# A change to a kernel

A Trainium2 kernel in raw Bass for eight cores. Each change is traced through the code before it is run; then its result is given, and at the end why.

## The inputs

From the reference program:

~~~python
kernel_name = 'mk_adj_preln_d1_adj_r2_b5b278'
_drawn_inputs = setup_inputs
def setup_inputs(seed: int=0):
    np.random.seed(seed)
    _w = jnp.asarray
    def _rec_inputs():
        import jax
        import jax.numpy as jnp
        _gk = jax.random.key(seed)
        x = -0.0001538 + 1 * jax.random.normal(jax.random.fold_in(_gk, 1), (8, 1024, 384), jnp.float32)
        _a = jax.random.bernoulli(jax.random.fold_in(_gk, 2), 0.00195312, (8, 1024, 1024))
        _af = _a.astype(jnp.float32)
        _af = _af * jax.random.uniform(jax.random.fold_in(_gk, 3), (8, 1024, 1024), jnp.float32, 0.05, 0.999992)
        adj = _af
        return (x, adj)
    x, adj = _rec_inputs()
    def _L0_gnn_setup():
        import jax, jax.numpy as jnp
        import numpy as np
        B, N, D, H = (8, 512, 384, 12)
        HD = D // H
        def _split_heads(x):
            b, n, _ = x.shape
            return x.reshape(b, n, H, HD).transpose(0, 2, 1, 3)
        key = jax.random.key(seed)
        ks = jax.random.split(key, 10)
        input_graph = jax.random.normal(ks[0], (B, N, D), dtype=jnp.float32)
        u = jax.random.uniform(ks[1], (B, N, N), dtype=jnp.float32)
        keep = jax.random.uniform(ks[2], (B, N, N)) < 0.15
        adj = jnp.where(keep, u, 0.0)
        s = 1.0 / np.sqrt(D)
        Wq = jax.random.normal(ks[3], (D, D), dtype=jnp.float32) * s
        bq = jnp.zeros((D,), dtype=jnp.float32)
        Wk = jax.random.normal(ks[4], (D, D), dtype=jnp.float32) * s
        bk = jnp.zeros((D,), dtype=jnp.float32)
        Wv = jax.random.normal(ks[5], (D, D), dtype=jnp.float32) * s
        bv = jnp.zeros((D,), dtype=jnp.float32)
        beta = jnp.asarray(0.1, dtype=jnp.float32)
        return {'input_graph': input_graph, 'adj': adj, 'Wq': Wq, 'bq': bq, 'Wk': Wk, 'bk': bk, 'Wv': Wv, 'bv': bv, 'beta': beta}
    _L0_gnn_all = _L0_gnn_setup()
    _L0_gnn_in = {k: v for k, v in _L0_gnn_all.items() if k in ('Wq', 'bq', 'Wk', 'bk', 'Wv', 'bv', 'beta')}
    del _L0_gnn_all
    return {'x': x, 'adj': adj, 'L0_gnn_Wq': _L0_gnn_in['Wq'], 'L0_gnn_bq': _L0_gnn_in['bq'], 'L0_gnn_Wk': _L0_gnn_in['Wk'], 'L0_gnn_bk': _L0_gnn_in['bk'], 'L0_gnn_Wv': _L0_gnn_in['Wv'], 'L0_gnn_bv': _L0_gnn_in['bv'], 'L0_gnn_beta': _L0_gnn_in['beta']}
def setup_inputs(seed=0):
    import zlib
    import numpy as np
    out = dict(_drawn_inputs(seed))
    spreads = {'L0_gnn_bq': (0.0, 0.776), 'L0_gnn_bk': (0.0, 0.8), 'L0_gnn_bv': (0.0, 0.1)}
    factors = {}
    for name, (base, spread) in spreads.items():
        noise = np.random.default_rng([zlib.crc32(name.encode()), seed]).standard_normal(out[name].shape)
        drawn = base * np.exp(spread * noise) if base else spread * noise
        out[name] = jnp.asarray(drawn.astype(out[name].dtype))
    for name, factor in factors.items():
        out[name] = (out[name] * factor).astype(out[name].dtype)
    return out
~~~

## The kernel

This version passes the check below.

~~~python
import math
from contextlib import ExitStack
import concourse.bass as bass
from concourse import mybir
B, N, D, H = 8, 1024, 384, 12
HD = D // H
P = 128
NT = N // P
KC = D // P
GH = P // HD
NG = H // GH
CW = 512
NHALF = N // CW
TPH = CW // P
EPS = 1e-5
SCALE = 1.0 / math.sqrt(HD)
MASKED = 9.0e15
BIG = 3.0e38
TERMS = ((0, 0), (1, 0), (0, 1))
SK = len(TERMS) * HD
PAIR = 2
PAIRS = NT // PAIR
S_SLOTS = 2
P_SLOTS = 4
T_SLOTS = 2 * GH
UNITS = H * NT
PAIR_UNITS = PAIR * H
GROUP_UNITS = PAIR * GH
GROUPS = UNITS // GROUP_UNITS
BLOCKS = 2 * KC * NHALF
K_BLOCKS = KC * NHALF
LAST_UNITS = UNITS - GROUP_UNITS
ROUND = 4
ROUNDS = UNITS // ROUND
WEIGH_FROM = 3
BLOCKED = GROUPS - 2
BATCHES = ((0, NG), (NG, 2 * NG), (2 * NG, 3 * NG), (3 * NG, BLOCKED))
RELAYED = 16 * GH * GH
T_BANKS = 3
K0, K1, Q0, Q1 = range(4)
BLOCK_ORDER = ((K0, 0), (Q0, 0), (K0, 1), (Q0, 1), (K1, 0), (K1, 1), (K0, 2), (K1, 2), (Q0, 2),
               (Q1, 0), (Q1, 1), (Q1, 2))
FIRST_OF_HALF1 = BLOCK_ORDER.index((K1, 0))
TURN_DURING = BLOCK_ORDER.index((Q0, 1))
LOW_LAST = (0, 2, 1)
FIRST_TILES = 2
W_PIECES = ((0, 1), (1, KC))
ADD_FROM = (0, 0, 0, 1, 1, len(BATCHES))
LATE_V = 2
EARLY_BLOCKS = BLOCKS - KC
STD_TILES = ((0, 2), (2, TPH), (TPH, NT))
WARM_UP = 12
WARM_AFTER = (0, 7)
X_TILES = ((0, 1), (1, 2), (2, 3), (3, TPH), (TPH, 6), (6, NT))
DMA = 16
STACKED = DMA * len(TERMS)
DVE_MASKS = 2
def piece(c):
    return 0 if c == 0 else 1
def unit(u):
    pair, r = divmod(u, PAIR_UNITS)
    h, s = divmod(r, PAIR)
    if u >= LAST_UNITS:
        s, j = divmod(u - LAST_UNITS, GH)
        h = H - GH + j
    return PAIR * pair + s, h, s
def turned_to(u):
    t, h, s = unit(u)
    return (t // PAIR * H + h) % T_SLOTS, s
def visit(q):
    w = q - WEIGH_FROM
    return divmod(w, 2) if 0 <= w < 2 * (GROUPS - 1) else None
def finished(q):
    n, half = divmod(q - WEIGH_FROM, 2)
    return n if half == 1 and 0 <= n < GROUPS - 1 else None
def turned_order():
    order = []
    def turn(u, half):
        if 0 <= u < UNITS:
            order.append((u, half))
    for q in range(ROUNDS):
        u = ROUND * q
        turn(u - 3, 0)
        turn(u - 3, 1)
        turn(u - 2, 0)
        turn(u - 1, 0)
        turn(u - 2, 1)
        turn(u - 1, 1)
        turn(u, 0)
        turn(u, 1)
    for u in range(UNITS - 3, UNITS):
        turn(u, 0)
        turn(u, 1)
    banks, last, here = {}, {}, {}
    for i, turned in enumerate(order):
        b = i % T_BANKS
        banks[turned], last[turned] = b, here.get(b)
        here[b] = turned
    return banks, last
T_BANK, T_BEFORE = turned_order()
def gnn_layer_kernel(nc, x, adj, Wq, bq, Wk, bk, Wv, bv, beta, out):
    fp32, f32r = mybir.dt.float32, mybir.dt.float32r
    ALU, ACT = mybir.AluOpType, mybir.ActivationFunctionType
    x_t = x.rearrange("(t p) d -> p t d", p=P)
    ctx = ExitStack()
    with ctx:
        def sb(name, shape, where=ctx):
            return where.enter_context(nc.sbuf_tensor(name, shape, fp32))
        def bank(name, banks=1):
            return ctx.enter_context(nc.psum_tensor(name, [P, banks, CW], fp32))
        def sem(name):
            return ctx.enter_context(nc.semaphore(name))
        ident = sb("ident", [P, P])
        b_k, nbq = (sb(n, [P, KC]) for n in ("b_k", "nbq"))
        b_rows = sb("b_rows", [2 * KC, P])
        b_v = sb("b_v", [P, D])
        nbeta = sb("nbeta", [P, 1])
        stats = sb("stats", [P, NT, 6])
        mv = sb("mv", [P, NT, 2])
        veps, rstd, expo = (sb(n, [P, NT]) for n in ("veps", "rstd", "expo"))
        v = sb("v", [P, NT, D])
        adj_t = sb("adj_t", [P, N])
        mask = [sb(f"mask{i}", [P, N]) for i in range(2 * PAIR)]
        adj_early = mask[DVE_MASKS:2 * DVE_MASKS]
        nmax = [sb(f"nmax{i}", [P, PAIR, H]) for i in range(2)]
        rsum = [sb(f"rsum{i}", [P, GH, NG, PAIR]) for i in range(2)]
        rinv = sb("rinv", [P, GH, NG, PAIR])
        r_block = sb("r_block", [P, GH, NG, PAIR])
        oT = [sb(f"oT{i}", [P, PAIR, P]) for i in range(2)]
        o_sb = sb("o_sb", [P, NG, PAIR * P])
        x_res = sb("x_res", [P, NG, PAIR * GH, HD])
        x_last = x_res[:, BLOCKED % NG:].rearrange("p s b d -> p s (b d)")
        xb = sb("xb", [P, NT, D])
        ks = sb("ks", [SK, H, N])
        with ExitStack() as early:
            w_raw = [sb(f"w_raw{i}", [P, KC, D], early) for i in range(3)]
        qs = sb("qs", [SK, H, CW])
        with ExitStack() as early:
            wk = sb("wk", [P, 2, KC, D], early)
            k_stage = [sb("k_stage0", [P, 2, N], early)]
            hT0 = sb("hT0", [P, 2, KC, TPH, P], early)
            wv = sb("wv", [P, 2, KC, D], early)
            k_stage += [sb("k_stage1", [P, 2, N], early)]
            sb("unused", [P, CW], early)
            hT1 = sb("hT1", [P, 2, KC, TPH, P], early)
            wq = sb("wq", [P, 2, KC, D], early)
            k_stage += [sb("k_stage2", [P, 2, N], early)]
        q_stage = xb[:].rearrange("p t d -> p (t d)").rearrange("p (c s n) -> p c s n", s=2, c=KC)
        with ExitStack() as units:
            prob = [sb(f"prob{i}", [P, N], units) for i in range(P_SLOTS)]
            pT = [sb(f"pT{i}", [P, NT, PAIR, P], units) for i in range(T_SLOTS)]
        pT = pT[:4] + pT[-1:] + pT[4:-1]
        def stage(s, c, part):
            return k_stage[c][:, part, CW * s:CW * (s + 1)] if s < Q0 else q_stage[:, c, part]
        def h_half(part, i, half):
            return (hT0, hT1)[half][:, part, i]
        def h_tile(part, t):
            return (hT0, hT1)[t // TPH][:, part, :, t % TPH]
        ps_s = bank("ps_s", 2 * S_SLOTS)
        ps_t = [bank(f"ps_t{i}") for i in range(T_BANKS)]
        ps_o = bank("ps_o")
        ps_h = (*ps_t, ps_o)
        ps_v = (ps_o, ps_t[2])
        def kq_bank(m):
            return ps_s[:, m % 4] if m < EARLY_BLOCKS else ps_o[:, 0]
        x_ld = [sem(f"x_ld{i}") for i in range(len(X_TILES))]
        wk_ld, wq_ld = ([sem(f"{n}_ld{i}") for i in range(len(W_PIECES))] for n in ("wk", "wq"))
        wv_ld = sem("wv_ld")
        b_ld, bv_ld, beta_ld = sem("b_ld"), sem("bv_ld"), sem("beta_ld")
        b_mm, b_moved = sem("b_mm"), sem("b_moved")
        c_set = sem("c_set")
        c_neg = sem("c_neg")
        bn_done = sem("bn_done")
        mv_done = sem("mv_done")
        ve_done = sem("ve_done")
        rstd_done = sem("rstd_done")
        xn_done = sem("xn_done")
        ht_mm = sem("ht_mm")
        h_hi, h_lo = sem("h_hi"), sem("h_lo")
        wk_hi, wk_lo, wk_last_lo = sem("wk_hi"), sem("wk_lo"), sem("wk_last_lo")
        wq_hi, wq_lo = sem("wq_hi"), sem("wq_lo")
        wv_hi, wv_lo = sem("wv_hi"), sem("wv_lo")
        kq_mm = sem("kq_mm")
        kq_hi, kq_lo = sem("kq_hi"), sem("kq_lo")
        late_full, late_hi, late_lo = sem("late_full"), sem("late_hi"), sem("late_lo")
        st_k = [[sem(f"st_k{c}{j}") for j in range(GH)] for c in range(KC)]
        st_q0 = [[sem(f"st_q0{c}{j}") for j in range(GH)] for c in range(KC)]
        st_q1 = [sem(f"st_q1{j}") for j in range(GH)]
        v_mm, v_ev = sem("v_mm"), sem("v_ev")
        v_copied, v_biased = sem("v_copied"), sem("v_biased")
        adj_early_ld, adj_ld = sem("adj_early_ld"), sem("adj_ld")
        m_set = sem("m_set")
        m_part = sem("m_part")
        m_done = sem("m_done")
        qk_done = sem("qk_done")
        max_done = sem("max_done")
        exp_done = sem("exp_done")
        t_done = [sem(f"t_done{i}") for i in range(2)]
        pt_moved = [sem(f"pt_moved{i}") for i in range(2)]
        pv_done = sem("pv_done")
        ri_done = sem("ri_done")
        r_ld = sem("r_ld")
        o_done, o_scaled = sem("o_done"), sem("o_scaled")
        o_moved, ot_done, o_divided = sem("o_moved"), sem("ot_done"), sem("o_divided")
        x_added = sem("x_added")
        res_done = sem("res_done")
        last_pv_done, last_o_moved = sem("last_pv_done"), sem("last_o_moved")
        last_ot_done, last_ri_done = sem("last_ot_done"), sem("last_ri_done")
        last_res_done = sem("last_res_done")
        xr_ld, xl_ld = sem("xr_ld"), sem("xl_ld")
        out_st = sem("out_st")
        block = ctx.enter_context(nc.Block())
        def stack_q0(queue, c, j):
            for g, (_, b) in enumerate(TERMS):
                queue.dma_start(qs[HD * g:HD * (g + 1), GH * c + j, :],
                                stage(Q0, c, b)[HD * j:HD * (j + 1)]).then_inc(st_q0[c][j], DMA)
        @block.sync
        def _(sp):
            def load_x(i):
                tiles = slice(*X_TILES[i])
                sp.dma_start(xb[:, tiles, :], x_t[:, tiles, :]).then_inc(x_ld[i], DMA)
            def load_w(i, src, ld, n):
                cols = slice(P * W_PIECES[n][0], P * W_PIECES[n][1])
                sp.dma_start(w_raw[i][:, :, cols], src.rearrange("(c p) n -> p c n", p=P)[:, :, cols]).then_inc(ld, DMA)
            for i in range(4):
                load_x(i)
            load_w(0, Wk, wk_ld[0], 0)
            load_w(1, Wq, wq_ld[0], 0)
            for i, src in enumerate((bk, bq)):
                sp.dma_start(b_rows[KC * i:KC * (i + 1), :], src.rearrange("(c p) -> c p", p=P)).then_inc(b_ld, DMA)
            load_x(4)
            load_x(5)
            load_w(0, Wk, wk_ld[1], 1)
            load_w(1, Wq, wq_ld[1], 1)
            sp.dma_start(w_raw[2][:], Wv.rearrange("(c p) n -> p c n", p=P)).then_inc(wv_ld, DMA)
            sp.dma_start(nbeta[:], beta.rearrange("(o n) -> o n", o=1).to_broadcast([P, 1])).then_inc(beta_ld, DMA)
            for t in range(DVE_MASKS):
                sp.dma_start(adj_early[t][:], adj[P * t:P * (t + 1), :]).then_inc(adj_early_ld, DMA)
            sp.dma_start(b_v[:], bv.rearrange("(o n) -> o n", o=1).to_broadcast([P, D])).then_inc(bv_ld, DMA)
            def stack_k(c, j):
                for g, (a, _) in enumerate(TERMS):
                    sp.dma_start(ks[HD * g:HD * (g + 1), GH * c + j, :],
                                 k_stage[c][HD * j:HD * (j + 1), a]).then_inc(st_k[c][j], DMA)
            for c in range(KC):
                sp.wait_ge(kq_lo, BLOCK_ORDER.index((K1, c)) + 1)
                for j in range(GH):
                    stack_k(c, j)
            sp.wait_ge(kq_lo, BLOCK_ORDER.index((Q0, KC - 1)) + 1)
            for j in range(GH):
                stack_q0(sp, KC - 1, j)
            def stack_q1(j):
                for g, (_, b) in enumerate(TERMS):
                    sp.dma_start(qs[HD * g:HD * (g + 1), j::GH, :],
                                 q_stage[HD * j:HD * (j + 1), :, b]).then_inc(st_q1[j], DMA)
            def rows(a, pair):
                return a[PAIR * P * pair:PAIR * P * (pair + 1), :]
            def by_block(a, n, j):
                pair, g = divmod(n, NG)
                return rows(a, pair).rearrange("(b r) (g j d) -> g j r b d", r=HD, j=GH, d=HD)[g, j]
            def last_cols(a, first, count):
                cols = slice(first, first + count)
                return rows(a, PAIRS - 1).rearrange("(s p) d -> p s d", p=P)[:, :, cols]
            def load_x_res(i):
                if i > 0:
                    sp.wait_ge(out_st, DMA * GH * BATCHES[i - 1][1])
                for n in range(*BATCHES[i]):
                    for j in range(GH):
                        sp.dma_start(x_res[HD * j:HD * (j + 1), n % NG], by_block(x, n, j)).then_inc(xr_ld, DMA)
            def relay_sums(i):
                here = slice(0, BATCHES[i][1] - BATCHES[i][0])
                sp.wait_ge(ri_done, i + 1)
                if i > 0:
                    sp.wait_ge(o_scaled, BATCHES[i - 1][1])
                for j in range(GH):
                    for b in range(GH):
                        sp.dma_start(r_block[HD * j:HD * (j + 1), b, here],
                                     rinv[HD * b:HD * (b + 1), j, here]).then_inc(r_ld, DMA)
            def store(i):
                sp.wait_ge(res_done, i + 1)
                for n in range(*BATCHES[i]):
                    for j in range(GH):
                        sp.dma_start(by_block(out, n, j), x_res[HD * j:HD * (j + 1), n % NG]).then_inc(out_st, DMA)
            for i in range(len(BATCHES)):
                load_x_res(i)
                if i == PAIRS - 1:
                    sp.dma_start(x_last, last_cols(x, D - 2 * P, 2 * P)).then_inc(xl_ld, DMA)
                if i == 1:
                    for j in range(GH):
                        sp.wait_ge(qk_done, PAIR_UNITS + PAIR * (H - GH + j + 1))
                        if j == 0:
                            sp.wait_ge(late_lo, KC)
                        stack_q1(j)
                relay_sums(i)
                store(i)
            sp.wait_ge(x_added, 1)
            sp.dma_start(last_cols(out, D - 2 * P, P), x_last[:, :, 0:P]).then_inc(out_st, DMA)
            for s in range(PAIR):
                sp.wait_ge(last_res_done, GH * (s + 1))
                sp.dma_start(last_cols(out, D - P, P)[:, s], x_last[:, s, P:2 * P]).then_inc(out_st, DMA)
            sp.wait_ge(out_st, DMA * (GH * BLOCKED + 1 + PAIR))
        @block.gpsimd
        def _(pool):
            nc.gpsimd.memset(ident[:], 0.0).then_inc(c_set, 1)
            nc.gpsimd.memset(expo[:], -0.5).then_inc(c_set, 1)
            pool.wait_ge(c_set, 2)
            nc.gpsimd.affine_select(out=ident[:], in_=ident[:], compare_op=ALU.not_equal, fill=1.0, base=0,
                                    pattern=[[-1, P]], channel_multiplier=1).then_inc(c_set, 1)
            def load_adj(t):
                pool.dma_start(adj_t[:], adj[P * t:P * (t + 1), :]).then_inc(adj_ld, DMA)
            def invert_std(i):
                part = slice(*STD_TILES[i])
                pool.wait_ge(ve_done, i + 1)
                nc.gpsimd.tensor_tensor(rstd[:, part], veps[:, part], expo[:, part], ALU.pow).then_inc(rstd_done, 1)
            invert_std(0)
            invert_std(1)
            invert_std(2)
            pool.wait_ge(wk_hi, len(W_PIECES))
            pool.wait_ge(xn_done, NT)
            cols = slice(P * (KC - 1), P * KC)
            nc.gpsimd.tensor_tensor(wk[:, 1, :, cols].bitcast(f32r), w_raw[0][:, :, cols], wk[:, 0, :, cols],
                                    ALU.subtract).then_inc(wk_last_lo, 1)
            load_adj(DVE_MASKS)
            for c in range(KC - 1):
                pool.wait_ge(kq_lo, BLOCK_ORDER.index((Q0, c)) + 1)
                if c == 0:
                    pool.wait_ge(wk_lo, KC - 1)
                    pool.wait_ge(wk_last_lo, 1)
                    pool.wait_ge(wq_lo, KC)
                else:
                    pool.wait_ge(wv_lo, 1)
                for j in range(GH):
                    stack_q0(pool, c, j)
            def add_x(i):
                first, stop = BATCHES[i]
                pool.wait_ge(r_ld, RELAYED * (i + 1))
                for n in range(first, stop):
                    o = o_sb[:, n % NG].rearrange("p (s b d) -> p s b d", s=PAIR, d=HD)
                    pool.wait_ge(o_done, n + 1)
                    nc.gpsimd.tensor_tensor(o, o, r_block[:, :, n % NG].rearrange("p b s -> p s b").unsqueeze(3).to_broadcast([P, PAIR, GH, HD]),
                                            ALU.mult).then_inc(o_scaled, 1)
                pool.wait_ge(o_scaled, stop)
                pool.wait_ge(xr_ld, DMA * GH * stop)
                cols = x_res[:, 0:stop - first].rearrange("p g b d -> p g (b d)")
                nc.gpsimd.tensor_tensor(cols, o_sb[:, 0:stop - first], cols, ALU.add).then_inc(res_done, 1)
            def add_last_x():
                pool.wait_ge(o_divided, 1)
                pool.wait_ge(xl_ld, DMA)
                cols = x_last[:, :, 0:P]
                nc.gpsimd.tensor_tensor(cols, o_sb[:, BLOCKED % NG].rearrange("p (s n) -> p s n", s=PAIR), cols, ALU.add).then_inc(x_added, 1)
            def finish_late():
                pool.wait_ge(bv_ld, DMA)
                for t in range(NT - LATE_V, NT):
                    pool.wait_ge(v_copied, t - (NT - LATE_V) + 1)
                    nc.gpsimd.tensor_tensor(v[:, t, :], v[:, t, :], b_v[:], ALU.add).then_inc(v_biased, 1)
                for m in range(EARLY_BLOCKS, BLOCKS):
                    s, c = BLOCK_ORDER[m]
                    high, low = stage(s, c, 0), stage(s, c, 1)
                    pool.wait_ge(late_full, m - EARLY_BLOCKS + 1)
                    nc.gpsimd.tensor_copy(high.bitcast(f32r), low).then_inc(late_hi, 1)
                    pool.wait_ge(late_hi, m - EARLY_BLOCKS + 1)
                    nc.gpsimd.tensor_tensor(low.bitcast(f32r), low, high, ALU.subtract).then_inc(late_lo, 1)
            pool.wait_ge(m_done, DVE_MASKS)
            for t in range(DVE_MASKS, NT):
                m = mask[t % (2 * PAIR)]
                pool.wait_ge(adj_ld, DMA * (t - DVE_MASKS + 1))
                if t >= 2 * PAIR:
                    pool.wait_ge(max_done, PAIR_UNITS * (t // PAIR - 1))
                nc.gpsimd.tensor_scalar(m[:], adj_t[:], 0.0, MASKED, ALU.is_le, ALU.mult).then_inc(m_part, 1)
                nc.gpsimd.tensor_scalar(adj_t[:], adj_t[:], nbeta[:, 0:1], None, ALU.mult).then_inc(m_part, 1)
                pool.wait_ge(m_part, 2 * (t - DVE_MASKS) + 2)
                nc.gpsimd.tensor_tensor(m[:], m[:], adj_t[:], ALU.add).then_inc(m_done, 1)
                if t + 1 < NT:
                    pool.wait_ge(m_done, t + 1)
                    load_adj(t + 1)
                if t == DVE_MASKS:
                    finish_late()
                if t + 1 >= 2 * PAIR:
                    for i in range(ADD_FROM[t + 1 - 2 * PAIR], ADD_FROM[t + 2 - 2 * PAIR]):
                        add_x(i)
            add_last_x()
        @block.scalar
        def _(act):
            def split_wk(n):
                cols = slice(P * W_PIECES[n][0], P * W_PIECES[n][1])
                act.wait_ge(wk_ld[n], DMA)
                nc.scalar.copy(wk[:, 0, :, cols].bitcast(f32r), w_raw[0][:, :, cols]).then_inc(wk_hi, 1)
            def split_wq(n):
                cols = slice(P * W_PIECES[n][0], P * W_PIECES[n][1])
                act.wait_ge(wq_ld[n], DMA)
                nc.scalar.activation(wq[:, 0, :, cols].bitcast(f32r), w_raw[1][:, :, cols], ACT.Copy,
                                     scale=-SCALE).then_inc(wq_hi, 1)
            def split_h(t):
                act.wait_ge(ht_mm, t + 1)
                nc.scalar.activation(h_tile(0, t).bitcast(f32r),
                                     ps_h[t % 4][:, 0, 0:D].rearrange("p (c n) -> p c n", c=KC),
                                     ACT.Relu).then_inc(h_hi, 1)
            def stage_high(m):
                s, c = BLOCK_ORDER[m]
                act.wait_ge(kq_mm, m + 1)
                if m == 0:
                    act.wait_ge(b_moved, 2)
                nc.scalar.activation(stage(s, c, 0).bitcast(f32r), kq_bank(m), ACT.Identity,
                                     bias=(b_k if s < Q0 else nbq)[:, c:c + 1]).then_inc(kq_hi, 1)
            split_h(0)
            split_h(1)
            split_wk(0)
            split_h(2)
            split_h(3)
            split_wq(0)
            stage_high(0)
            split_wk(1)
            stage_high(1)
            split_wq(1)
            stage_high(2)
            for t in range(TPH, NT):
                split_h(t)
            act.wait_ge(wv_ld, DMA)
            nc.scalar.copy(wv[:, 0].bitcast(f32r), w_raw[2][:]).then_inc(wv_hi, 1)
            for m in range(3, EARLY_BLOCKS):
                stage_high(m)
            def copy_v(t):
                act.wait_ge(v_mm, t + 1)
                nc.scalar.copy(v[:, t, :], ps_v[t % 2][:, 0, 0:D]).then_inc(v_copied, 1)
            def stage_full(m):
                s, c = BLOCK_ORDER[m]
                act.wait_ge(kq_mm, m + 1)
                for j in range(GH):
                    act.wait_ge(st_q0[c][j], STACKED)
                nc.scalar.activation(stage(s, c, 1), kq_bank(m), ACT.Identity,
                                     bias=nbq[:, c:c + 1]).then_inc(late_full, 1)
            def exponentials(u):
                t, h, s = unit(u)
                pair = t // PAIR
                act.wait_ge(max_done, u + 1)
                if u % PAIR_UNITS == 0 and pair >= 2:
                    act.wait_ge(ri_done, pair - 1)
                p = prob[u % P_SLOTS]
                nc.scalar.activation(p[:], p[:], ACT.Exp, bias=nmax[pair % 2][:, s, h:h + 1], scale=-1.0,
                                     accum_out=rsum[pair % 2][:, h % GH, h // GH, s:s + 1]).then_inc(exp_done, 1)
            def move_pt(u, half):
                act.wait_ge(t_done[half], u + 1)
                if u >= 2 * GROUP_UNITS:
                    act.wait_ge(pv_done, u // GROUP_UNITS - 1)
                if u in (4, 8):
                    for j in range(GH):
                        act.wait_ge(st_k[u // 4][j], STACKED)
                slot, s = turned_to(u)
                nc.scalar.copy(pT[slot][:, TPH * half:TPH * (half + 1), s],
                               ps_t[T_BANK[u, half]][:, 0].rearrange("p (k n) -> p k n", k=TPH)).then_inc(pt_moved[half], 1)
            def move_last_o(s):
                act.wait_ge(last_pv_done, s + 1)
                nc.scalar.copy(oT[1][:, s], ps_s[:, s, 0:P]).then_inc(last_o_moved, 1)
            def move(u):
                if u >= 0:
                    move_pt(u, 1)
            for q in range(ROUNDS):
                u = ROUND * q
                exponentials(u)
                if q == 0:
                    copy_v(NT - LATE_V)
                exponentials(u + 1)
                if q == 0:
                    copy_v(NT - 1)
                if q < WEIGH_FROM:
                    stage_full(EARLY_BLOCKS + q)
                move(u - 2)
                move(u - 1)
                move(u)
                exponentials(u + 2)
                move(u + 1)
                exponentials(u + 3)
            move(UNITS - 2)
            move(UNITS - 1)
            move_last_o(0)
            move_last_o(1)
        @block.vector
        def _(dve):
            def statistics(t):
                for i, (first, _) in enumerate(X_TILES):
                    if t == first:
                        dve.wait_ge(x_ld[i], DMA)
                nc.vector.bn_stats(stats[:, t, :], xb[:, t, :]).then_inc(bn_done, 1)
            def moments(i):
                tiles, part = range(*STD_TILES[i]), slice(*STD_TILES[i])
                for t in tiles:
                    dve.wait_ge(bn_done, t + 1)
                    nc.vector.bn_aggr(mv[:, t, :], stats[:, t, :]).then_inc(mv_done, 1)
                dve.wait_ge(mv_done, part.stop)
                nc.vector.tensor_scalar(veps[:, part], mv[:, part, 1], EPS, None, ALU.add).then_inc(ve_done, 1)
            def normalise(t):
                for i, (first, _) in enumerate(STD_TILES):
                    if t == first:
                        dve.wait_ge(rstd_done, i + 1)
                nc.vector.tensor_scalar(xb[:, t, :], xb[:, t, :], mv[:, t, 0:1], rstd[:, t:t + 1],
                                        ALU.subtract, ALU.mult).then_inc(xn_done, 1)
            def split_h(t):
                dve.wait_ge(h_hi, t + 1)
                nc.vector.scalar_tensor_tensor(h_tile(1, t).bitcast(f32r),
                                               ps_h[t % 4][:, 0, 0:D].rearrange("p (c n) -> p c n", c=KC), 0.0,
                                               h_tile(0, t), ALU.max, ALU.subtract).then_inc(h_lo, 1)
            def stage_low(m):
                s, c = BLOCK_ORDER[m]
                dve.wait_ge(kq_hi, m + 1)
                nc.vector.scalar_tensor_tensor(stage(s, c, 1).bitcast(f32r), kq_bank(m),
                                               (b_k if s < Q0 else nbq)[:, c:c + 1], stage(s, c, 0),
                                               ALU.add, ALU.subtract).then_inc(kq_lo, 1)
            def split_wk(c):
                cols = slice(P * c, P * (c + 1))
                dve.wait_ge(wk_hi, piece(c) + 1)
                nc.vector.tensor_tensor(wk[:, 1, :, cols].bitcast(f32r), w_raw[0][:, :, cols], wk[:, 0, :, cols],
                                        ALU.subtract).then_inc(wk_lo, 1)
            def split_wq(c):
                cols = slice(P * c, P * (c + 1))
                dve.wait_ge(wq_hi, piece(c) + 1)
                nc.vector.scalar_tensor_tensor(wq[:, 1, :, cols].bitcast(f32r), w_raw[1][:, :, cols], -SCALE,
                                               wq[:, 0, :, cols], ALU.mult, ALU.subtract).then_inc(wq_lo, 1)
            def move_v(t):
                dve.wait_ge(v_mm, t + 1)
                nc.vector.tensor_tensor(v[:, t, :], ps_v[t % 2][:, 0, 0:D], b_v[:], ALU.add).then_inc(v_ev, 1)
            def make_mask(t):
                if t == 0:
                    dve.wait_ge(adj_early_ld, DMA * DVE_MASKS)
                nc.vector.tensor_scalar(mask[t][:], adj_early[t][:], 0.0, MASKED, ALU.is_le, ALU.mult).then_inc(m_set, 1)
                dve.wait_ge(m_set, t + 1)
                nc.vector.scalar_tensor_tensor(mask[t][:], adj_early[t][:], nbeta[:, 0:1], mask[t][:],
                                               ALU.mult, ALU.add).then_inc(m_done, 1)
            for i in range(2):
                for t in range(*STD_TILES[i]):
                    statistics(t)
                moments(i)
                if i == 0:
                    normalise(0)
                    normalise(1)
            split_h(0)
            split_h(1)
            normalise(2)
            normalise(3)
            split_wk(0)
            split_h(2)
            split_h(3)
            dve.wait_ge(b_mm, 1)
            nc.vector.tensor_copy(b_k[:], ps_s[:, 3, 0:KC]).then_inc(b_moved, 1)
            nc.vector.tensor_scalar(nbq[:], ps_s[:, 3, KC:2 * KC], -SCALE, None, ALU.mult).then_inc(b_moved, 1)
            statistics(4)
            statistics(5)
            split_wq(0)
            statistics(6)
            statistics(7)
            moments(2)
            split_wk(1)
            for t in range(TPH, NT):
                normalise(t)
            split_wq(1)
            stage_low(0)
            for t in range(TPH, NT):
                split_h(t)
            stage_low(1)
            stage_low(2)
            stage_low(3)
            split_wq(2)
            stage_low(4)
            dve.wait_ge(wv_hi, 1)
            nc.vector.tensor_tensor(wv[:, 1].bitcast(f32r), w_raw[2][:], wv[:, 0], ALU.subtract).then_inc(wv_lo, 1)
            dve.wait_ge(beta_ld, DMA)
            nc.vector.tensor_scalar(nbeta[:], nbeta[:], -1.0, None, ALU.mult).then_inc(c_neg, 1)
            dve.wait_ge(c_neg, 1)
            for m in range(5, EARLY_BLOCKS):
                if m - 5 < DVE_MASKS:
                    make_mask(m - 5)
                stage_low(m)
            dve.wait_ge(bv_ld, DMA)
            for t in range(NT - LATE_V):
                move_v(t)
            def masked_max(u):
                t, h, s = unit(u)
                dve.wait_ge(qk_done, u + 1)
                if u >= P_SLOTS:
                    dve.wait_ge(t_done[1], u - P_SLOTS + 1)
                if h == 0:
                    dve.wait_ge(m_done, t + 1)
                b = 2 * (u % S_SLOTS)
                nc.vector.tensor_tensor_reduce(
                    out=prob[u % P_SLOTS][:], in0=ps_s[:, b:b + 2, :],
                    in1=mask[t % (2 * PAIR)][:].rearrange("p (a n) -> p a n", a=2), scale=1.0, scalar=BIG,
                    op0=ALU.add, op1=ALU.min, accum_out=nmax[t // PAIR % 2][:, s, h:h + 1]).then_inc(max_done, 1)
            def move_pt(u, half):
                dve.wait_ge(t_done[half], u + 1)
                if u >= 2 * GROUP_UNITS:
                    dve.wait_ge(pv_done, u // GROUP_UNITS - 1)
                if u in (4, 8):
                    for j in range(GH):
                        dve.wait_ge(st_k[u // 4][j], STACKED)
                slot, s = turned_to(u)
                nc.vector.tensor_copy(pT[slot][:, TPH * half:TPH * (half + 1), s],
                                      ps_t[T_BANK[u, half]][:, 0].rearrange("p (k n) -> p k n", k=TPH)).then_inc(pt_moved[half], 1)
            def invert_sums(i):
                first, stop = BATCHES[i]
                here = slice(0, stop - first)
                dve.wait_ge(exp_done, GROUP_UNITS * stop)
                if i > 0:
                    dve.wait_ge(r_ld, RELAYED * i)
                nc.vector.reciprocal(rinv[:, :, here], rsum[first // NG % 2][:, :, here]).then_inc(ri_done, 1)
            def turn_blocks(n):
                dve.wait_ge(pv_done, n + 1)
                if n >= NG:
                    dve.wait_ge(res_done, n // NG)
                nc.vector.transpose(o_sb[:, n % NG], ps_o[:, 0, 0:PAIR * P]).then_inc(o_done, 1)
            def move_o():
                dve.wait_ge(pv_done, GROUPS - 1)
                nc.vector.tensor_copy(oT[0][:], ps_o[:, 0, 0:PAIR * P].rearrange("p (s n) -> p s n", s=PAIR)).then_inc(o_moved, 1)
            def invert_last_sums(g):
                dve.wait_ge(exp_done, UNITS)
                nc.vector.reciprocal(rinv[:, :, g:NG], rsum[(PAIRS - 1) % 2][:, :, g:NG]).then_inc(last_ri_done, 1)
            def divide():
                g = BLOCKED % NG
                dve.wait_ge(last_ri_done, 1)
                dve.wait_ge(ot_done, 1)
                dve.wait_ge(res_done, PAIRS - 1)
                nc.vector.tensor_tensor(o_sb[:, g].rearrange("p (s h d) -> p s h d", s=PAIR, d=HD),
                                        ps_o[:, 0, PAIR * P:].rearrange("p (s h d) -> p s h d", s=PAIR, d=HD),
                                        rinv[:, :, g].rearrange("p h s -> p s h").unsqueeze(3).to_broadcast([P, PAIR, GH, HD]),
                                        ALU.mult).then_inc(o_divided, 1)
            def divide_last(s):
                dve.wait_ge(last_ri_done, 1)
                dve.wait_ge(last_ot_done, s + 1)
                if s == 0:
                    dve.wait_ge(xl_ld, DMA)
                for j in range(GH):
                    cols = x_last[:, s, P + HD * j:P + HD * (j + 1)]
                    nc.vector.scalar_tensor_tensor(cols, ps_s[:, 2 + s, HD * j:HD * (j + 1)], rinv[:, j, NG - 1, s:s + 1], cols,
                                                   ALU.mult, ALU.add).then_inc(last_res_done, 1)
            def move(u):
                if u >= 0:
                    move_pt(u, 0)
            for q in range(ROUNDS):
                u = ROUND * q
                masked_max(u)
                masked_max(u + 1)
                move(u - 2)
                move(u - 1)
                masked_max(u + 2)
                move(u)
                masked_max(u + 3)
                move(u + 1)
                n = finished(q)
                if n is not None:
                    turn_blocks(n)
                for i, (_, stop) in enumerate(BATCHES):
                    if finished(q + 1) == stop - 1:
                        invert_sums(i)
            move_o()
            move(UNITS - 2)
            move(UNITS - 1)
            invert_last_sums(BLOCKED % NG)
            divide()
            for s in range(PAIR):
                divide_last(s)
        @block.tensor
        def _(pe):
            pe.wait_ge(c_set, 3)
            def warm(times):
                for _ in range(times):
                    nc.tensor.matmul(ps_s[:, 1, 0:P], ident[:], ident[:], start=True, stop=True)
            def turn_h(t):
                pe.wait_ge(xn_done, t + 1)
                if t >= 4:
                    pe.wait_ge(h_lo, t - 3)
                for c in range(KC):
                    last = nc.tensor.transpose(ps_h[t % 4][:, 0, P * c:P * (c + 1)],
                                               xb[:, t, P * c:P * (c + 1)], ident[:])
                last.then_inc(ht_mm, 1)
            def order_of_terms(m):
                return LOW_LAST if m < FIRST_OF_HALF1 else tuple(range(len(TERMS)))
            def project_kq(m, n):
                s, c = BLOCK_ORDER[m]
                half, w = s % 2, (wk if s < Q0 else wq)
                a, b = TERMS[n]
                terms = order_of_terms(m)
                if n == 0:
                    if m == EARLY_BLOCKS:
                        pe.wait_ge(v_copied, 1)
                    elif m > EARLY_BLOCKS:
                        pe.wait_ge(late_full, m - EARLY_BLOCKS)
                    elif m >= 4:
                        pe.wait_ge(kq_lo, m - 3)
                    if m == 3:
                        pe.wait_ge(b_moved, 2)
                if m == FIRST_OF_HALF1:
                    pe.wait_ge(h_lo if b else h_hi, NT)
                if s == K0 and c == KC - 1 and a:
                    pe.wait_ge(wk_last_lo, 1)
                elif s == K0:
                    pe.wait_ge(wk_lo if a else wk_hi, c + 1 if a else piece(c) + 1)
                if s == Q0:
                    pe.wait_ge(wq_lo if a else wq_hi, c + 1 if a else piece(c) + 1)
                for i in range(KC):
                    last = nc.tensor.matmul(kq_bank(m), w[:, a, i, P * c:P * (c + 1)].bitcast(f32r),
                                            h_half(b, i, half).bitcast(f32r),
                                            start=(n == i == 0), stop=(n == terms[-1] and i == KC - 1))
                if n == terms[-1]:
                    last.then_inc(kq_mm, 1)
            def project_first(n, tiles):
                a, b = TERMS[n]
                pe.wait_ge(wk_lo if a else wk_hi, 1)
                pe.wait_ge(h_lo if b else h_hi, tiles.stop)
                for i in range(KC):
                    last = nc.tensor.matmul(ps_s[:, 0, P * tiles.start:P * tiles.stop], wk[:, a, i, 0:P].bitcast(f32r),
                                            hT0[:, b, i, tiles.start:tiles.stop].bitcast(f32r),
                                            start=(n == i == 0), stop=(n == LOW_LAST[-1] and i == KC - 1))
                if n == LOW_LAST[-1] and tiles.stop == TPH:
                    last.then_inc(kq_mm, 1)
            def turn_biases():
                pe.wait_ge(b_ld, 2 * DMA)
                nc.tensor.transpose(ps_s[:, 3, 0:2 * KC], b_rows[:], ident[0:2 * KC, 0:2 * KC]).then_inc(b_mm, 1)
            def project_v(t):
                if t == 0:
                    pe.wait_ge(wv_lo, 1)
                if t >= 2:
                    pe.wait_ge(v_ev, t - 1)
                for n, (a, b) in enumerate(TERMS):
                    for i in range(KC):
                        last = nc.tensor.matmul(ps_v[t % 2][:, 0, 0:D], h_tile(a, t)[:, i].bitcast(f32r),
                                                wv[:, b, i].bitcast(f32r),
                                                start=(n == i == 0), stop=(n == len(TERMS) - 1 and i == KC - 1))
                last.then_inc(v_mm, 1)
            def scores(u):
                t, h, s = unit(u)
                if u == 0:
                    for j in range(GH):
                        pe.wait_ge(st_k[0][j], STACKED)
                if t == 0:
                    pe.wait_ge(st_k[h // GH][h % GH], STACKED)
                    pe.wait_ge(st_q0[h // GH][h % GH], STACKED)
                if t == TPH and h < GH:
                    pe.wait_ge(st_q1[h], STACKED)
                if u == 0:
                    pe.wait_ge(kq_lo, EARLY_BLOCKS)
                if u >= S_SLOTS:
                    pe.wait_ge(max_done, u - S_SLOTS + 1)
                for k in range(NHALF):
                    last = nc.tensor.matmul(ps_s[:, 2 * (u % S_SLOTS) + k],
                                            qs[:, h, P * (t % TPH):P * (t % TPH + 1)].bitcast(f32r),
                                            ks[:, h, CW * k:CW * (k + 1)].bitcast(f32r), start=True, stop=True)
                last.then_inc(qk_done, 1)
            def wait_bank(turned):
                last = T_BEFORE[turned]
                if last is None:
                    if T_BANK[turned] == 2:
                        pe.wait_ge(v_copied, LATE_V)
                else:
                    pe.wait_ge(pt_moved[last[1]], last[0] + 1)
            def turn_probs(u, half):
                if half == 0:
                    pe.wait_ge(exp_done, u + 1)
                wait_bank((u, half))
                for k in range(TPH):
                    cols = slice(CW * half + P * k, CW * half + P * (k + 1))
                    last = nc.tensor.transpose(ps_t[T_BANK[u, half]][:, 0, P * k:P * (k + 1)], prob[u % P_SLOTS][:, cols], ident[:])
                last.then_inc(t_done[half], 1)
            def weigh_values(n, half):
                g = n % NG
                pe.wait_ge(pt_moved[half], GROUP_UNITS * (n + 1))
                if half == 0:
                    if n >= 1:
                        pe.wait_ge(o_done, n)
                    else:
                        pe.wait_ge(late_full, KC)
                        pe.wait_ge(v_ev, NT - LATE_V)
                        pe.wait_ge(v_biased, LATE_V)
                for k in range(TPH * half, TPH * (half + 1)):
                    for j in range(GH):
                        h = GH * g + j
                        last = nc.tensor.matmul(ps_o[HD * j:HD * (j + 1), 0, 0:PAIR * P], v[:, k, HD * h:HD * (h + 1)],
                                                pT[(GH * n + j) % T_SLOTS][:, k], start=(k == 0), stop=(k == NT - 1))
                if half == 1:
                    last.then_inc(pv_done, 1)
            def weigh_last_values(s):
                pe.wait_ge(max_done, UNITS - 1)
                for k in range(NT):
                    if k % TPH == 0:
                        pe.wait_ge(pt_moved[k // TPH], LAST_UNITS + GH * (s + 1))
                    for j in range(GH):
                        h = H - GH + j
                        last = nc.tensor.matmul(ps_s[HD * j:HD * (j + 1), s, 0:P], v[:, k, HD * h:HD * (h + 1)],
                                                pT[turned_to(LAST_UNITS + j)[0]][:, k, s], start=(k == 0), stop=(k == NT - 1))
                last.then_inc(last_pv_done, 1)
            def turn_last_output(s):
                pe.wait_ge(last_o_moved, s + 1)
                pe.wait_ge(max_done, UNITS)
                nc.tensor.transpose(ps_s[:, 2 + s, 0:P], oT[1][:, s], ident[:]).then_inc(last_ot_done, 1)
            def turn_output():
                pe.wait_ge(o_moved, 1)
                for s in range(PAIR):
                    last = nc.tensor.transpose(ps_o[:, 0, P * (PAIR + s):P * (PAIR + s + 1)], oT[0][:, s], ident[:])
                last.then_inc(ot_done, 1)
            warm(WARM_UP)
            for t in range(FIRST_TILES):
                turn_h(t)
                warm(WARM_AFTER[t])
            for n in LOW_LAST[:-1]:
                project_first(n, slice(0, FIRST_TILES))
            for t in range(FIRST_TILES, TPH):
                turn_h(t)
            turn_biases()
            project_first(LOW_LAST[-1], slice(0, FIRST_TILES))
            for n in LOW_LAST:
                project_first(n, slice(FIRST_TILES, TPH))
            for m in range(1, EARLY_BLOCKS):
                for i, n in enumerate(order_of_terms(m)):
                    project_kq(m, n)
                    if m == TURN_DURING and i < 2:
                        for t in (TPH + 2 * i, TPH + 2 * i + 1):
                            turn_h(t)
            for t in range(NT - LATE_V - 1):
                project_v(t)
            scores(0)
            project_v(NT - LATE_V - 1)
            scores(1)
            project_v(NT - LATE_V)
            def turn(u, half):
                if u >= 0:
                    turn_probs(u, half)
            for q in range(ROUNDS):
                u = ROUND * q
                if q > 0:
                    scores(u)
                turn(u - 3, 0)
                turn(u - 3, 1)
                if q > 0:
                    scores(u + 1)
                else:
                    scores(2)
                    project_v(NT - 1)
                    scores(3)
                if q < WEIGH_FROM:
                    for n in range(len(TERMS)):
                        project_kq(EARLY_BLOCKS + q, n)
                else:
                    weigh_values(*visit(q))
                turn(u - 2, 0)
                turn(u - 1, 0)
                turn(u - 2, 1)
                if q > 0:
                    scores(u + 2)
                turn(u - 1, 1)
                turn(u, 0)
                if q > 0:
                    scores(u + 3)
                turn(u, 1)
            turn(UNITS - 3, 0)
            turn(UNITS - 3, 1)
            weigh_values(GROUPS - 2, 1)
            turn(UNITS - 2, 0)
            turn(UNITS - 2, 1)
            turn_output()
            turn(UNITS - 1, 0)
            turn(UNITS - 1, 1)
            weigh_last_values(0)
            weigh_last_values(1)
            turn_last_output(0)
            turn_last_output(1)
BATCHED = ("x", "adj")
SHARED = ("L0_gnn_Wq", "L0_gnn_bq", "L0_gnn_Wk", "L0_gnn_bk", "L0_gnn_Wv", "L0_gnn_bv", "L0_gnn_beta")
def kernel(**inputs):
    import numpy as np
    import concourse.bacc as bacc
    from concourse.bass_utils import run_bass_kernel_spmd
    nc = bacc.Bacc("TRN2", target_bir_lowering=False, num_devices=1)
    maps, args = [{} for _ in range(B)], []
    for name in BATCHED + SHARED:
        a = np.ascontiguousarray(inputs[name]).reshape(np.shape(inputs[name]) or (1,))
        for core in range(B):
            maps[core][f"in_{name}"] = a[core] if name in BATCHED else a
        one = maps[0][f"in_{name}"]
        args.append(nc.dram_tensor(f"in_{name}", one.shape, mybir.dt.from_np(one.dtype), kind="ExternalInput").ap())
    args.append(nc.dram_tensor("out", (N, D), mybir.dt.float32, kind="ExternalOutput").ap())
    gnn_layer_kernel(nc, *args)
    r = run_bass_kernel_spmd(nc, maps, core_ids=list(range(B)))
    return np.stack([r.results[core]["out"] for core in range(B)])
~~~

## The check

Each version is built for the chip and then run in the instruction-level simulator with its race detector on. The run must end, and the outputs must be finite and agree with the reference within bounds. A version can fail by a data race, a semaphore race, a deadlock, NaN or inf, wrong values, a read of memory that it has not written, or a refusal by the build. The simulator fills memory that was never written with NaN and refuses most reads of bytes that still belong to an earlier tile. The race detector takes semaphore waits and drains, with what follows from them, as order. Queue order serves between TensorE's matmuls and transposes, except in the row-tile case below; on another engine it does not order a compute instruction's write after an earlier compute instruction's read, whatever the distance. It also counts as data races, when nothing orders them, two engines on one PSUM bank and 32-partition quadrant, reads included; two matmuls from different row tiles of one tiling mode into one bank and quadrant; and two Pool instructions in which different Q7 cores both read or both write the same 16 partitions, the cores being counted from each operand's start partition. A wait on an engine's compute instruction covers its earlier compute instructions. Most reads of SBUF or PSUM bytes last written under another tensor's name are refused, padding included.

## Change 1, to the kernel above

~~~diff
--- before.py
+++ after.py
@@ -161,6 +161,8 @@
         ps_o = bank("ps_o")
         ps_h = (*ps_t, ps_o)
         ps_v = (ps_o, ps_t[2])
+        def weighed(n):
+            return ps_o[:, 0, PAIR * P * (n // (GROUPS - 1)):PAIR * P * (n // (GROUPS - 1) + 1)]
         def kq_bank(m):
             return ps_s[:, m % 4] if m < EARLY_BLOCKS else ps_o[:, 0]
         x_ld = [sem(f"x_ld{i}") for i in range(len(X_TILES))]
@@ -281,15 +283,15 @@
                     for j in range(GH):
                         sp.dma_start(by_block(out, n, j), x_res[HD * j:HD * (j + 1), n % NG]).then_inc(out_st, DMA)
             for i in range(len(BATCHES)):
-                load_x_res(i)
-                if i == PAIRS - 1:
-                    sp.dma_start(x_last, last_cols(x, D - 2 * P, 2 * P)).then_inc(xl_ld, DMA)
                 if i == 1:
                     for j in range(GH):
                         sp.wait_ge(qk_done, PAIR_UNITS + PAIR * (H - GH + j + 1))
                         if j == 0:
                             sp.wait_ge(late_lo, KC)
                         stack_q1(j)
+                load_x_res(i)
+                if i == PAIRS - 1:
+                    sp.dma_start(x_last, last_cols(x, D - 2 * P, 2 * P)).then_inc(xl_ld, DMA)
                 relay_sums(i)
                 store(i)
             sp.wait_ge(x_added, 1)
@@ -604,10 +606,10 @@
                 dve.wait_ge(pv_done, n + 1)
                 if n >= NG:
                     dve.wait_ge(res_done, n // NG)
-                nc.vector.transpose(o_sb[:, n % NG], ps_o[:, 0, 0:PAIR * P]).then_inc(o_done, 1)
+                nc.vector.transpose(o_sb[:, n % NG], weighed(n)).then_inc(o_done, 1)
             def move_o():
                 dve.wait_ge(pv_done, GROUPS - 1)
-                nc.vector.tensor_copy(oT[0][:], ps_o[:, 0, 0:PAIR * P].rearrange("p (s n) -> p s n", s=PAIR)).then_inc(o_moved, 1)
+                nc.vector.tensor_copy(oT[0][:], weighed(GROUPS - 2).rearrange("p (s n) -> p s n", s=PAIR)).then_inc(o_moved, 1)
             def invert_last_sums(g):
                 dve.wait_ge(exp_done, UNITS)
                 nc.vector.reciprocal(rinv[:, :, g:NG], rsum[(PAIRS - 1) % 2][:, :, g:NG]).then_inc(last_ri_done, 1)
@@ -617,7 +619,7 @@
                 dve.wait_ge(ot_done, 1)
                 dve.wait_ge(res_done, PAIRS - 1)
                 nc.vector.tensor_tensor(o_sb[:, g].rearrange("p (s h d) -> p s h d", s=PAIR, d=HD),
-                                        ps_o[:, 0, PAIR * P:].rearrange("p (s h d) -> p s h d", s=PAIR, d=HD),
+                                        weighed(GROUPS - 1).rearrange("p (s h d) -> p s h d", s=PAIR, d=HD),
                                         rinv[:, :, g].rearrange("p h s -> p s h").unsqueeze(3).to_broadcast([P, PAIR, GH, HD]),
                                         ALU.mult).then_inc(o_divided, 1)
             def divide_last(s):
@@ -636,15 +638,15 @@
                 u = ROUND * q
                 masked_max(u)
                 masked_max(u + 1)
+                n = finished(q)
+                if n is not None:
+                    turn_blocks(n)
                 move(u - 2)
                 move(u - 1)
                 masked_max(u + 2)
                 move(u)
                 masked_max(u + 3)
                 move(u + 1)
-                n = finished(q)
-                if n is not None:
-                    turn_blocks(n)
                 for i, (_, stop) in enumerate(BATCHES):
                     if finished(q + 1) == stop - 1:
                         invert_sums(i)
@@ -770,7 +772,7 @@
                 for k in range(TPH * half, TPH * (half + 1)):
                     for j in range(GH):
                         h = GH * g + j
-                        last = nc.tensor.matmul(ps_o[HD * j:HD * (j + 1), 0, 0:PAIR * P], v[:, k, HD * h:HD * (h + 1)],
+                        last = nc.tensor.matmul(weighed(n)[HD * j:HD * (j + 1), :], v[:, k, HD * h:HD * (h + 1)],
                                                 pT[(GH * n + j) % T_SLOTS][:, k], start=(k == 0), stop=(k == NT - 1))
                 if half == 1:
                     last.then_inc(pv_done, 1)
@@ -791,7 +793,7 @@
             def turn_output():
                 pe.wait_ge(o_moved, 1)
                 for s in range(PAIR):
-                    last = nc.tensor.transpose(ps_o[:, 0, P * (PAIR + s):P * (PAIR + s + 1)], oT[0][:, s], ident[:])
+                    last = nc.tensor.transpose(weighed(GROUPS - 1)[:, P * s:P * (s + 1)], oT[0][:, s], ident[:])
                 last.then_inc(ot_done, 1)
             warm(WARM_UP)
             for t in range(FIRST_TILES):
~~~

### Trace

1. Hunks in order.
 - New helper `weighed(n)`: a 256-column view of `ps_o`, chosen by `n // (GROUPS - 1)`.
 - SP loop: the `i == 1` block (`qk_done`, `late_lo`, `stack_q1`, `st_q1`, `qs`) goes ahead of `load_x_res` (`out_st`, `xr_ld`, `x_res`) and of the `x_last` load.
 - `turn_blocks`, `move_o`, `divide`, `weigh_values`, `turn_output`: `ps_o` slices become `weighed(...)`.
 - DVE round: `turn_blocks(n)` goes from after `move(u + 1)` to between `masked_max(u + 1)` and `move(u - 2)` (`pv_done`, `res_done`, `o_done`, `o_sb`).

2. Values of `weighed`. UNITS = 96 and GROUP_UNITS = 8, so GROUPS = 12 and the divisor is 11. n = 0..10 gives `ps_o[:, 0, 0:256]`; n = 11 gives `ps_o[:, 0, 256:512]`. `visit(q)` yields n = 0 at q = 3, n = 5 at q = 13, and n = 10, half 0 at q = 23; `weigh_values(GROUPS - 2, 1)` follows the loop. All of these use 0:256, as before. `move_o` uses `weighed(10)` = 0:256. `turn_output` writes `weighed(11)[:, P*s:P*(s+1)]`, which is 256:384 and 384:512, equal to the old `P * (PAIR + s)`. `divide` reads 256:512.

3. Legality of the views. `weighed(n)[HD*j:HD*(j+1), :]` is [32, 256] fp32 starting at partition 0, 32, 64 or 96: the same addresses and one bank. The code also slices views elsewhere (`x_last[:, :, 0:P]`). The helper is defined after `ps_o` and before all engine bodies. The name therefore alters no operand.

4. Does `stack_q1` lose an order given by `load_x_res(1)`'s wait `out_st >= DMA * GH * 3`? `stack_q1(j)` writes heads j, j+4, j+8 of `qs`. It waits `qk_done >= 24 + 2*(8+j+1)`: 42 for j = 0, 48 for j = 3. In pair 1, head 8+j ends at unit 24 + 2*(8+j) + 1, so the count covers the last read of each overwritten head. The earlier `stack_q0` writes were awaited by `scores` through `st_q0` before those reads. The source `q_stage` is closed by `late_lo >= KC`, with KC = 3 low halves. None of this came from `out_st`.

5. Can SP now block in a circle? SP reaches i = 1 after `store(0)`, as before. The waits end at `qk_done` 48, unit 47, PE round 11. What up to there needs `load_x_res(1)`? Only `add_x(1)` does, through `xr_ld`. `ADD_FROM` puts `add_x(0)` after mask 5 and `add_x(1..3)` after mask 7. Masks 4 and 5 want `max_done` 24, and `add_x(0)` uses batch 0 alone. The first DVE use of `res_done` 2 is `turn_blocks(6)` at q = 16. So units 0..47 never wait for batch 1's load. `relay_sums(1)` needs `ri_done` 2, from `invert_sums(1)` at q = 13, later than `stack_q1`. The chain is open-ended.

6. `x_res` and `xr_ld`. `load_x_res(1)` still waits 192 on `out_st`, that is, all 12 stores of batch 0. Those follow `res_done`, which follows `add_x(0)`'s wait of 192 on `xr_ld`. Batch 1 increments cannot meet that wait. At i = 3 the `x_last` load keeps its place after `load_x_res(3)`.

7. Moved `turn_blocks(n)` at q = 2n + 4, u = 8n + 16. Question: does `pv_done >= n + 1` depend on DVE moves that now sit behind it? The PE in that round does `scores(u)`, both halves of u-3, `scores(u + 1)`, then `weigh_values(n, 1)`.
 - `scores(u + 1)` needs `max_done` u, reached by `masked_max(u - 1)` in the last round.
 - Turn (u-3, 0) needs the bank of (u-5, 1), an ACT move. Turn (u-3, 1) needs (u-4, 0), DVE's `move(U)` of the previous round.
 - `weigh_values(n, 1)` wants `pt_moved[1]` = 8(n+1) = u - 8, long past.
 None needs `move(u - 2)` or later. First trip: n = 0, q = 4, u = 16, needing 8 moves.

8. `res_done` in the earlier place. n = 3 at q = 10 wants 1: `add_x(0)` needs `o_done` 3 (q = 8) and `ri_done` 1 (q = 7). n = 6 at q = 16 wants 2: `o_done` 6 (q = 14), `ri_done` 2 (q = 13), and masks 6 and 7 on `max_done` 48. n = 9 at q = 22 wants 3: `o_done` 9 (q = 20), `ri_done` 3 (q = 19). Every source is in an earlier round.

9. Bank sharing. The Trainium skill's PSUM page makes two engines on one bank and quadrant an error. `weigh_values(n + 1, 0)` waits `o_done >= n + 1`, so the PE re-enters `ps_o` only after the transpose. `o_sb[:, n % NG]` is rewritten after `res_done`, hence after Pool's reads. `move_o` waits `pv_done` 11, and `turn_output` waits `o_moved`.

10. Weighing: the renames are identities, and both moves keep their own waits. The riskiest is the early `turn_blocks`, closed by `weigh_values(*visit(q))` standing before `turn(u - 2, 0)` on the PE. The forecast is a pass.

Verdict before the run: it passes the check (chance of passing: 95 in 100).

### Result

The version passed the check.

## Why change 1 passed

A near version failed with a data race:

~~~text
PsumBankConflict: PSUM bank conflict (core 0): PE WRITE(ps_o) and the earlier DVE READ(ps_o) both use PSUM bank 7, partitions 0-31, and nothing orders them: the earlier instruction is DVE instruction #121 and engine PE is only synchronized with DVE instructions through #120.
Prior Instruction I-1223 : DVE StreamTranspose wait:S[pv_done]>=1 out=[dt.float32@o_sb_set:[[768, 128], [1, 256]]] in=[dt.float32@ps_o_set:[[512, 128], [1, 256]]]  update:S[o_done]++1
[cut]
~~~

From that version to this one:

~~~diff
--- before.py
+++ after.py
@@ -163,5 +163,5 @@
         ps_v = (ps_o, ps_t[2])
         def weighed(n):
-            return ps_o[:, 0, PAIR * P * (n % 2):PAIR * P * (n % 2 + 1)]
+            return ps_o[:, 0, PAIR * P * (n // (GROUPS - 1)):PAIR * P * (n // (GROUPS - 1) + 1)]
         def kq_bank(m):
             return ps_s[:, m % 4] if m < EARLY_BLOCKS else ps_o[:, 0]
@@ -639,4 +639,7 @@
                 masked_max(u)
                 masked_max(u + 1)
+                n = finished(q)
+                if n is not None:
+                    turn_blocks(n)
                 move(u - 2)
                 move(u - 1)
@@ -644,7 +647,4 @@
                 move(u)
                 masked_max(u + 3)
-                n = finished(q)
-                if n is not None:
-                    turn_blocks(n)
                 move(u + 1)
                 for i, (_, stop) in enumerate(BATCHES):
@@ -764,7 +764,7 @@
                 pe.wait_ge(pt_moved[half], GROUP_UNITS * (n + 1))
                 if half == 0:
-                    if n >= 2:
-                        pe.wait_ge(o_done, n - 1)
-                    elif n == 0:
+                    if n >= 1:
+                        pe.wait_ge(o_done, n)
+                    else:
                         pe.wait_ge(late_full, KC)
                         pe.wait_ge(v_ev, NT - LATE_V)
~~~

The change could most easily break at the reuse of `ps_o`. For n = 0 to 10 `weighed(n)` is columns 0:256, so the next group's first matmul overwrites what `turn_blocks(n)` reads. `if n >= 1: pe.wait_ge(o_done, n)`, which the change leaves alone, holds the PE until that transpose is counted.

The near version alternated halves by `n % 2` and loosened the wait to `if n >= 2: pe.wait_ge(o_done, n - 1)`, so group 1 had no `o_done` wait. Its message names the DVE StreamTranspose waiting `S[pv_done]>=1`, that is `turn_blocks(0)`, against a PE write of `ps_o` in bank 7. The PE instruction is not printed; it is likely a matmul of `weigh_values(1, 0)`. The PSUM page's rule decides: two engines may not use one bank and quadrant at once, even at disjoint columns. Two halves of one bank are therefore not a double buffer.

The earlier `turn_blocks` is safe because the PE issues `weigh_values(n, 1)` before `turn(u - 2, 0)`, so it needs no DVE move now behind the transpose. Moving `stack_q1` ahead of `load_x_res(1)` leaves its `qk_done` and `late_lo` waits in place.

On a chip. No chip run of this version is shown, and a pass in the simulator leaves that open.

The trace in hindsight. The forecast was right. Step 9 decided it: bank 7 is re-entered by the PE only after `o_done >= n + 1`, the order whose loosening the near version's message reports. Step 7 carries the moved transpose; recounted, q = 2n + 4 gives u = 8n + 16, the bank of (u-3, 0) was last (u-5, 1), that of (u-3, 1) was (u-4, 0), and u - 8 equals 8(n + 1). Steps 4, 5 and 8 also recount: 42 and 48 for `qk_done`, ADD_FROM ending in add_x(1..3), and every `res_done` source in an earlier round. The pass settles in the simulator the doubts about a circular wait through SP or DVE; no step rested on left-out lines.

To carry over. When a PSUM accumulator's columns are renamed or split within one bank, check that the writer still waits for the other engine's last read of that bank: different columns give no safety, only another bank or quadrant does. When the reader is moved earlier in its queue, check that its producer needs nothing now queued behind it.
